# A change to a kernel

A Trainium2 kernel in raw Bass. Each change is traced through the code before it is run; then its result is given, and at the end why.

## The inputs

From the reference program:

~~~python
kernel_name = 'mk_flamingo_gated_d2_seqx_r8_2ea24b'
~~~

The reference program's inputs, by name, type and shape:

~~~text
x: float32 [32, 56, 128]
ctx_768: float32 [32, 1500, 96]
g_xattn: float32 [2]
g_ffn: float32 [2]
L0_xattn_ln1_g: float32 [128]
L0_xattn_ln1_b: float32 [128]
L0_xattn_ln2_g: float32 [96]
L0_xattn_ln2_b: float32 [96]
L0_xattn_Wq: float32 [128, 128]
L0_xattn_bq: float32 [128]
L0_xattn_Wk: float32 [96, 128]
L0_xattn_bk: float32 [128]
L0_xattn_Wv: float32 [96, 128]
L0_xattn_bv: float32 [128]
L0_xattn_Wo: float32 [128, 128]
L0_xattn_bo: float32 [128]
L0_ffn_k0: bool [256, 512]
L0_ffn_k1: bool [512, 512]
L0_ffn_k2: bool [512, 128]
L0_ffn_s0: float32 []
L0_ffn_s1: float32 []
L0_ffn_s2: float32 []
L1_xattn_Wq: float32 [128, 1024]
L1_xattn_Wk: float32 [96, 1024]
L1_xattn_Wv: float32 [96, 1024]
L1_xattn_Wo: float32 [1024, 128]
L1_xattn_bo: float32 [128]
L1_ffn_gate_kernel: float32 [128, 16]
L1_ffn_gate_bias: float32 [16]
L1_ffn_w_gate: float32 [16, 128, 64]
L1_ffn_w_up: float32 [16, 128, 64]
L1_ffn_w_down: float32 [16, 64, 128]
L1_ffn_sw_gate: float32 [128, 128]
L1_ffn_sw_up: float32 [128, 128]
L1_ffn_sw_down: float32 [128, 128]
~~~

## The kernel

This version passes the check below. Parts that the changes do not touch are left out, as marked.

~~~python
import concourse.bass as bass
from concourse import mybir
from contextlib import ExitStack
def flamingo_two_layer_kernel(nc, a, out):
    fp32, bf16, fp16, u8 = mybir.dt.float32, mybir.dt.bfloat16, mybir.dt.float16, mybir.dt.uint8
    ALU = mybir.AluOpType
    ACT = mybir.ActivationFunctionType
    AX = mybir.AxisListType
    NB, S, D = a["x"].shape
    NK, C = a["ctx_768"].shape[1:]
    C1 = C + 1
    TOK = NB * S
    G = 4
    GT = TOK // G
    GB = NB // G
    J = 12
    KP = NK // J
    H, DH = 16, 64
    HH = H // 2
    HQ = HH * S
    E0 = a["L0_xattn_Wq"].shape[1]
    MT = 112
    NT = GT // MT
    KC = NK // 3
    FF = a["L0_ffn_k1"].shape[0]
    FT = FF // 128
    NE = a["L1_ffn_w_gate"].shape[0]
    ME = a["L1_ffn_w_gate"].shape[2]
    NP = NE // 2
    EPS = 1e-05
    NGATE = 27
    MAXAT = [(0, 1), (2,), (3, 4), (5,), (6, 7), (8,), (9, 10), (11,), (), (), (), ()]
    ORDER = [NP] + list(range(NP))
    UN = 2 * J
    NATW = C1 + 1
    ctx = ExitStack()
    with ctx:
        def sb(name, shape, dt=fp32):
            return ctx.enter_context(nc.sbuf_tensor(name, shape, dt))
        def sem(name):
            return ctx.enter_context(nc.semaphore(name))
        def wait(eng, s, value):
            if not isinstance(value, int) or value > 0:
                eng.wait_ge(s, value)
        ps = ctx.enter_context(nc.psum_tensor("ps", [128, 8, 512], fp32))
        def bank16(n, dt):
            return ps[:, n, :].bitcast(dt)
        AU = sb("AU", [128, NB, 2, HQ])
        AUhi = AU[:, :, :, :].bitcast(bf16)
# ... lines 50 to 57 left out
        def carver(flat, at):
            pos = [at]
            def carve(words, dt=fp32, rows=128):
                v = flat[0:rows, pos[0]:pos[0] + words]
                pos[0] += words
                return v if dt == fp32 else v.bitcast(dt)
            return carve
        carve = carver(work[:, :], 0)
        raw = [carve(J * C, rows=KP) for _ in range(2)]
        nat_hi = [carve(J * NATW // 2, bf16, KP).rearrange("p (j c) -> p j c", j=J) for _ in range(2)]
        nat_lo = [carve(J * NATW // 2, fp16, KP).rearrange("p (j c) -> p j c", j=J) for _ in range(2)]
        T_hi = [carve(J * 64, bf16).rearrange("p (j k) -> p j k", j=J) for _ in range(2)]
        T_lo = [carve(J * 64, fp16).rearrange("p (j k) -> p j k", j=J) for _ in range(2)]
        P = [carve(HQ, rows=KP) for _ in range(4)]
# ... lines 72 to 85 left out
        SLOT = 2 * HQ
# ... lines 87 to 100 left out
        A0_hi = carve((TOK + 128) // 2, bf16)
        A0_lo = carve((TOK + 128) // 2, fp16)
# ... lines 103 to 143 left out
        mx = sb("mx", [MT, NT, 3])
        mneg = sb("mneg", [MT, NT], bf16)
        mx0 = sb("mx0", [S, 3])
        mneg0 = sb("mneg0", [128, 1], bf16)
        names = """w_in pass const prep_pe prep_ev prep_misc gates
            ln_mean ln_xc ln_sq ln_var ln_ve ln_rs ln_bc ln_xn
            x1 q0 qT a0 a0hi a0lo
            stA smA rsA x2 natA_hi natA_lo fillA fevA maxA redA negA mtA rowA qkA expA ploA pvA uA
# ... lines 152 to 156 left out
        s_rawC = [sem(f"s_rawC{n}") for n in range(2)]
# ... lines 158 to 184 left out
        NL = 16 * (len(loads) + len(loads2))
# ... lines 186 to 190 left out
            def load_a(b, k):
                wait(eng, s["natA_lo"], b - 1)
                eng.dma_start(raw[k], ctx_v[b]).then_inc(s_rawA[k], 16)
# ... lines 194 to 203 left out
            def load_c(b, k):
                wait(eng, s["natC_lo"], b - 1)
                eng.dma_start(raw[k], ctx_v[b]).then_inc(s_rawC[k], 16)
# ... lines 207 to 223 left out
        def _(eng):
# ... lines 225 to 228 left out
            for t in (idf, idb, idh):
                eng.memset(t[:, :], 0.0).then_inc(s["const"], 1)
                n += 1
            eng.memset(lower[:, :, :], 1.0).then_inc(s["const"], 1)
            eng.memset(spread[:, :], 0.0).then_inc(s["const"], 1)
            for k in range(2):
                eng.memset(nat_hi[k][:, :, C:C1], 1.0).then_inc(s["const"], 1)
                eng.memset(nat_lo[k][:, :, C:C1], 0.0).then_inc(s["const"], 1)
                eng.memset(T_hi[k], 0.0).then_inc(s["const"], 1)
                eng.memset(T_lo[k], 0.0).then_inc(s["const"], 1)
            eng.memset(mneg0[:, :], 0.0).then_inc(s["const"], 1)
            eng.memset(A0_hi[:, TOK:TOK + 128], 0.0).then_inc(s["const"], 1)
            n += 1 + 1 + 8 + 2
            eng.wait_ge(s["const"], n)
            for t in (idf, idb, idh):
                eng.affine_select(out=t[:, :], in_=t[:, :], compare_op=ALU.not_equal, fill=1.0,
                                  base=0, pattern=[[-1, 128]], channel_multiplier=1).then_inc(s["const"], 1)
            eng.affine_select(out=spread[:, :], in_=spread[:, :], compare_op=ALU.not_equal, fill=1.0,
                              base=-C, pattern=[[0, C]], channel_multiplier=1).then_inc(s["const"], 1)
            eng.affine_select(out=lower[:, :, :], in_=lower[:, :, :], compare_op=ALU.is_ge, fill=0.0,
                              base=-1, pattern=[[1, NE], [-1, NE]], channel_multiplier=0)\
               .then_inc(s["const"], 1)
            def ln_power(n):
                eng.wait_ge(s["ln_ve"], n + 1)
                eng.tensor_tensor(rstd[:, :], rstd[:, :], nhalf[0:MT, :].to_broadcast([MT, NT]), ALU.pow)\
                   .then_inc(s["ln_rs"], 1)
# ... lines 255 to 257 left out
            def rstd_a(b):
                eng.wait_ge(s["smA"], 7 * b + 7)
                eng.tensor_tensor(sm[:, 4, :], sm[:, 4, :], nhalf[0:KP, :].to_broadcast([KP, J]), ALU.pow).then_inc(s["rsA"], 1)
            def split(b, k, hi, lo):
                src = raw[k].rearrange("p (j c) -> p j c", j=J)
                eng.sem_inc(s["pass"], 1)
                eng.tensor_copy(nat_hi[k][:, :, 0:C], src).then_inc(hi, 1)
                eng.wait_ge(hi, b + 1)
                eng.tensor_tensor(nat_lo[k][:, :, 0:C], src, nat_hi[k][:, :, 0:C], ALU.subtract)\
                   .then_inc(lo, 1)
            def prep_a(b, k):
                rstd_a(b)
                eng.wait_ge(s["x2"], b + 1)
                wait(eng, s["pvA"], b - 1)
                split(b, k, s["natA_hi"], s["natA_lo"])
            prep_a(0, 0)
            prep_a(1, 1)
            with eng.Fori(1, NB // 2) as i:
# ... lines 276 to 281 left out
                   .then_inc(s["zrow"], 1)
                eng.wait_ge(s["zrow"], g + 1)
                ln_power(2 * G + 2 * g + 1)
            def prep_c(b, k):
                eng.wait_ge(s_rawC[k], 16 * (b // 2) + 16 if isinstance(b, int) else b * 8 + (16 - 8 * k))
                wait(eng, s["pvC"], UN * (b - 1))
                split(b, k, s["natC_hi"], s["natC_lo"])
            eng.wait_ge(s["pvA"], NB)
            prep_c(0, 0)
            prep_c(1, 1)
            with eng.Fori(1, NB // 2) as i:
                for k in range(2):
                    prep_c(2 * i + k, k)
            eng.wait_ge(s["pvC"], UN * NB)
            eng.memset(pairsel, 1.0).then_inc(s["sel"], 1)
            eng.wait_ge(s["sel"], 1)
# ... lines 298 to 308 left out
        def _(eng):
            for dst, src in loads2:
                eng.dma_start(dst, src).then_inc(s["w_in"], 16)
            eng.wait_ge(s["w_in"], NL)
            eng.activation(rows[:, 0:4], rows[:, 0:4], ACT.Tanh).then_inc(s["gates"], 1)
            def ln_square(n):
                eng.wait_ge(s["ln_xc"], n + 1)
                eng.activation(sqv[:, :], xc[:, :], ACT.Square).then_inc(s["ln_sq"], 1)
            with eng.Fori(0, G) as g:
# ... lines 318 to 322 left out
                eng.activation(A0_hi[0:C1, bass.ds(g * GT, GT)], ps[0:C1, 3, 0:GT], ACT.Copy)\
                   .then_inc(s["a0hi"], 1)
            def fill_evac(src_bank, q, k, sig):
                T, dt = (T_hi, bf16) if q < 2 else (T_lo, fp16)
                src = bank16(src_bank, dt)[0:C1, 0:6 * 128].rearrange("p (j k) -> p j k", j=6)
                eng.activation(T[k][0:C1, 6 * (q % 2):6 * (q % 2) + 6, 0:KP], src[:, :, 0:KP], ACT.Copy)\
                   .then_inc(sig, 1)
            def fills_a(b, k):
                for q in range(4):
                    eng.wait_ge(s["fillA"], 4 * b + q + 1)
                    fill_evac((4, 7)[q % 2], q, k, s["fevA"])
            def body_a(b, k, more):
                for u in range(2):
                    eng.wait_ge(s["qkA"], 2 * b + u + 1)
                    wait(eng, s["pvA"], b - 1)
                    slot = 2 * k + u
                    eng.activation(P[slot][:, 0:6 * S], ps[0:KP, u, 0:6 * S], ACT.Exp).then_inc(s["expA"], 1)
                if more:
                    fills_a(b + 1, 1 - k)
                eng.wait_ge(s["pvA"], b + 1)
                eng.activation(U0[:, bass.ds(b * S, S)], ps[0:C1, 3, 0:S], ACT.Copy).then_inc(s["uA"], 1)
            fills_a(0, 0)
            body_a(0, 0, True)
            body_a(1, 1, True)
            with eng.Fori(1, NB // 2 - 1) as i:
                for k in range(2):
                    body_a(2 * i + k, k, True)
            body_a(NB - 2, 0, True)
            body_a(NB - 1, 1, False)
            with eng.Fori(0, G) as g:
                eng.wait_ge(s["oB"], g + 1)
                eng.activation(qT[:, :], ps[:, 2, 0:GT], ACT.Identity, bias=bvA[:, :]).then_inc(s["oTB"], 1)
# ... lines 355 to 370 left out
            def u_evac(b, h):
                eng.wait_ge(s["pvC"], UN * b + J * (h + 1))
                eng.activation(AU[0:C1, b, h, :], ps[0:C1, 3 + h, 0:HQ], ACT.Copy).then_inc(s["uC"], 1)
            def body_c(b, k, first, last):
                for u in range(UN):
                    slot = u % 4
                    eng.wait_ge(s["qkC"], UN * b + u + 1)
                    wait(eng, s["pvC"], UN * b + u - 3)
                    eng.activation(P[slot][:, :], ps[0:KP, u % 3, 0:HQ], ACT.Exp).then_inc(s["expC"], 1)
                    if u == 2 and not first:
                        u_evac(b - 1, 1)
                    if u == J + 2:
                        u_evac(b, 0)
                    if 6 <= u < 10 and not last:
                        q = u - 6
                        eng.wait_ge(s["fillC"], 4 * (b + 1) + q + 1)
                        fill_evac(7, q, 1 - k, s["fevC"])
            for q in range(4):
                eng.wait_ge(s["fillC"], q + 1)
                fill_evac(7, q, 0, s["fevC"])
            body_c(0, 0, True, False)
# ... lines 392 to 396 left out
            with eng.Fori(0, G) as g:
# ... lines 398 to 400 left out
                eng.wait_ge(s["lg"], g + 1)
                eng.activation(gw["e1"], ps[0:MT, 6, 0:NT * NE], ACT.Exp, scale=-1.0).then_inc(s["ge"], 1)
                for i in range(NP + 1):
                    eng.wait_ge(s["gu"], (NP + 1) * g + i + 1)
# ... lines 405 to 411 left out
        def _(eng):
            eng.wait_ge(s["w_in"], NL)
            ev = [0]
            def take():
                eng.wait_ge(s["prep_pe"], ev[0] + 1)
                ev[0] += 1
                return ps[:, ev[0] % 2, :]
            for t in range(4):
                n = min(4, 14 - 4 * t)
                eng.tensor_copy(xT[:, 512 * t:512 * t + 128 * n], take()[:, 0:128 * n]).then_inc(s["prep_ev"], 1)
            eng.tensor_copy(sc[:, :], take()[:, 0:7 + NE]).then_inc(s["prep_ev"], 1)
            eng.tensor_tensor(bvA[:, :], take()[:, 0:1], bv0, ALU.add).then_inc(s["prep_ev"], 1)
            eng.tensor_scalar(wvA[:, :], wv0[:, :], cols[0:C, 2:3], None, ALU.mult).then_inc(s["prep_misc"], 1)
# ... lines 425 to 427 left out
            eng.tensor_scalar(wk0[:, :], wk0[:, :], cols[0:C, 2:3], None, ALU.mult).then_inc(s["prep_misc"], 1)
# ... lines 429 to 433 left out
                    eng.tensor_copy(dst[:, 4 * t:4 * t + 4, :], v[:, :, 0:width]).then_inc(s["prep_ev"], 1)
# ... lines 435 to 442 left out
                eng.tensor_copy(Nh[:, h0:h0 + 7:2, :], v).then_inc(s["prep_ev"], 1)
            eng.tensor_tensor(w0[:, :], k0u[:, 0, :], k0u[:, 1, :], ALU.subtract).then_inc(s["prep_misc"], 1)
            eng.tensor_scalar(w1[:, :, :], k1u, 2.0, -1.0, ALU.mult, ALU.add).then_inc(s["prep_misc"], 1)
            eng.tensor_scalar(w2[:, :, :], k2u, 2.0, -1.0, ALU.mult, ALU.add).then_inc(s["prep_misc"], 1)
            eng.wait_ge(s["prep_ev"], 5)
            eng.tensor_scalar(sx[:, 0:1], sc[:, 4:5], 4.0, None, ALU.mult).then_inc(s["prep_misc"], 1)
            eng.tensor_scalar(sx[:, 1:2], sc[:, 5:6], 2.0, None, ALU.mult).then_inc(s["prep_misc"], 1)
            eng.tensor_tensor(sx[:, 2:3], sc[:, 2:3], sc[:, 6:7], ALU.mult).then_inc(s["prep_misc"], 1)
            eng.wait_ge(s["prep_ev"], ev[0])
            eng.wait_ge(s["prep_misc"], 8)
            def layer_norm(n, src):
                eng.wait_ge(s["ln_mean"], n + 1)
                eng.tensor_tensor(xc[:, :], src, ps[:, 0, 0:GT], ALU.subtract).then_inc(s["ln_xc"], 1)
                eng.wait_ge(s["ln_var"], n + 1)
                eng.tensor_scalar(rstd[:, :], ps[0:MT, 1, 0:NT], EPS, None, ALU.add).then_inc(s["ln_ve"], 1)
                eng.wait_ge(s["ln_bc"], n + 1)
                eng.tensor_tensor(xn[:, :], xc[:, :], ps[:, 0, 0:GT], ALU.mult).then_inc(s["ln_xn"], 1)
                eng.wait_ge(s["ln_xn"], n + 1)
# ... lines 461 to 469 left out
            def stats(b, k):
                eng.wait_ge(s_rawA[k], 16 * (b // 2) + 16 if isinstance(b, int) else b * 8 + (16 - 8 * k))
                src = raw[k].rearrange("p (j c) -> p j c", j=J)
                for j in range(J):
                    eng.bn_stats(st[:, j, :], src[:, j, :]).then_inc(s["stA"], 1)
                eng.wait_ge(s["stA"], J * b + J)
                eng.tensor_tensor(sm[:, 0, :], st[:, :, 1], st[:, :, 4], ALU.add).then_inc(s["smA"], 1)
                eng.tensor_tensor(sm[:, 1, :], st[:, :, 1], st[:, :, 4], ALU.subtract).then_inc(s["smA"], 1)
                eng.tensor_tensor(sm[:, 2, :], st[:, :, 2], st[:, :, 5], ALU.add).then_inc(s["smA"], 1)
                eng.wait_ge(s["smA"], 7 * b + 3)
                eng.scalar_tensor_tensor(sm[:, 3, :], sm[:, 1, :], 0.25, sm[:, 1, :], ALU.mult, ALU.mult)\
                   .then_inc(s["smA"], 1)
                eng.tensor_scalar(sm[:, 4, :], sm[:, 2, :], 1.0 / C, EPS, ALU.mult, ALU.add)\
                   .then_inc(s["smA"], 1)
                eng.tensor_scalar(sm[:, 0, :], sm[:, 0, :], 0.5, None, ALU.mult).then_inc(s["smA"], 1)
                eng.wait_ge(s["smA"], 7 * b + 6)
                eng.tensor_tensor(sm[:, 4, :], sm[:, 4, :], sm[:, 3, :], ALU.add).then_inc(s["smA"], 1)
            def normalise(b, k):
                src = raw[k].rearrange("p (j c) -> p j c", j=J)
                eng.wait_ge(s["rsA"], b + 1)
                for j in range(J):
                    ins = eng.tensor_scalar(src[:, j, :], src[:, j, :], sm[:, 0, j:j + 1], sm[:, 4, j:j + 1],
                                            ALU.subtract, ALU.mult)
                ins.then_inc(s["x2"], 1)
            def maxima_a(b):
                for c in range(3):
                    eng.wait_ge(s["maxA"], 3 * b + c + 1)
                    eng.tensor_reduce(mx0[:, c:c + 1], ps[0:S, 5 + c % 2, 0:KC], AX.X, ALU.max)\
                       .then_inc(s["redA"], 1)
                eng.wait_ge(s["redA"], 3 * b + 3)
                wait(eng, s["mtA"], b)
                eng.tensor_reduce(mneg0[0:S, :], mx0[:, :], AX.X, ALU.max, negate=True).then_inc(s["negA"], 1)
            def row_a(b):
                eng.wait_ge(s["mtA"], b + 1)
                row = A0_hi[C:C1, bass.ds(b * S, S)]
                eng.tensor_tensor(row, bank16(2, bf16)[0:1, 0:S], row, ALU.add).then_inc(s["rowA"], 1)
            def body_a(b, k, more1, more2):
                if more2:
                    stats(b + 2, k)
                for u in range(2):
                    slot = 2 * k + u
                    eng.wait_ge(s["expA"], 2 * b + u + 1)
                    eng.tensor_tensor(P_lo[slot][:, 0:6 * S], P[slot][:, 0:6 * S],
                                      P[slot].bitcast(bf16)[:, 1:12 * S:2], ALU.subtract).then_inc(s["ploA"], 1)
                if more1:
                    maxima_a(b + 1)
                if more2:
                    normalise(b + 2, k)
                if more1:
                    row_a(b + 1)
            stats(0, 0)
            normalise(0, 0)
            stats(1, 1)
            normalise(1, 1)
            maxima_a(0)
            row_a(0)
            body_a(0, 0, True, True)
# ... lines 527 to 534 left out
            with eng.Fori(0, G) as g:
                cs = bass.ds(g * GT, GT)
                eng.wait_ge(s["bcB"], g + 1)
                eng.tensor_tensor(xc[0:C, :], U0[0:C, cs], ps[0:C, 0, 0:GT], ALU.mult).then_inc(s["unB"], 1)
                eng.wait_ge(s["ybB"], g + 1)
                eng.scalar_tensor_tensor(xT[:, cs], yb[:, :], sc[:, 0:1], xT[:, cs], ALU.mult, ALU.add)\
# ... lines 541 to 558 left out
                for h in range(H):
# ... lines 560 to 562 left out
                    eng.tensor_tensor(AUlo[0:C, bs, h // HH, HQ + at:HQ + at + S],
                                      ps[0:C, h % 4, 0:GT].rearrange("p (b q) -> p b q", b=GB),
                                      AUhi[0:C, bs, h // HH, at:at + S], ALU.subtract).then_inc(s["alo"], 1)
            def maximum(g, n):
                eng.wait_ge(s["maxC"], J * g + n + 1)
                eng.tensor_reduce(mx[:, n // 3, n % 3:n % 3 + 1], ps[0:MT, 5 + n % 2, 0:KC], AX.X, ALU.max)\
                   .then_inc(s["redC"], 1)
            def negate(g):
                eng.wait_ge(s["redC"], J * g + J)
                wait(eng, s["mtC"], g)
                eng.tensor_reduce(mneg[:, :], mx[:, :, :], AX.X, ALU.max, negate=True).then_inc(s["negC"], 1)
            def row_c(g, b, h):
                eng.wait_ge(s["mtC"], g + 1)
                eng.tensor_copy(AUhi[C:C1, b, h, 0:HQ], bank16(5, bf16)[0:1, 0:HQ]).then_inc(s["rowC"], 1)
            def body_c(b, k, last):
                for u in range(UN):
                    slot = u % 4
                    eng.wait_ge(s["expC"], UN * b + u + 1)
                    eng.tensor_tensor(P_lo[slot][:, :], P[slot][:, :], P[slot].bitcast(bf16)[:, 1:2 * HQ:2],
                                      ALU.subtract).then_inc(s["ploC"], 1)
                    h, j = u // J, u % J
                    if h == 1 and last:
                        continue
                    for n in MAXAT[j]:
                        maximum(2 * b + h + 1, n)
                    if j == 7:
                        negate(2 * b + h + 1)
                    if j == 9:
                        row_c(2 * b + h + 1, b + h, 1 - h)
            eng.wait_ge(s["zrow"], G)
            for n in range(J):
                maximum(0, n)
            negate(0)
            row_c(0, 0, 0)
            body_c(0, 0, False)
            with eng.Fori(0, NB // 2 - 1) as i:
                body_c(2 * i + 1, 1, False)
                body_c(2 * i + 2, 0, False)
            body_c(NB - 1, 1, True)
            def link(n):
                eng.wait_ge(s["gate"], n)
            eng.wait_ge(s["sumD"], 16)
            eng.reciprocal(recip[:, :], recip[:, :]).then_inc(s["recD"], 1)
            with eng.Fori(0, G) as g:
# ... lines 607 to 624 left out
                n = [0]
                def done(ins):
                    n[0] += 1
                    ins.then_inc(s["gate"], 1)
                    eng.wait_ge(s["gate"], n0 + n[0])
                te = lambda t: t.rearrange("p (t e) -> p t e", t=NT)
# ... lines 631 to 635 left out
                def ranks(v, rank, k, m):
                    v = v.rearrange("p (k m) -> p k m", k=k)
                    sh = [MT, k, m, m]
                    other = v.unsqueeze(2).to_broadcast(sh)
                    own = v.unsqueeze(3).to_broadcast(sh)
                    gt = gw["gt"][:, 0:k * m * m].rearrange("p (k e j) -> p k e j", k=k, e=m)
                    eq = gw["eq"][:, 0:k * m * m].rearrange("p (k e j) -> p k e j", k=k, e=m)
                    done(eng.tensor_tensor(gt, other, own, ALU.is_gt))
                    done(eng.tensor_tensor(eq, other, own, ALU.is_equal))
                    done(eng.tensor_tensor(eq, eq, lower[:, 0:m, 0:m].unsqueeze(1).to_broadcast(sh), ALU.mult))
                    done(eng.tensor_tensor(gt, gt, eq, ALU.add))
                    done(eng.tensor_reduce(rank.rearrange("p (k m) -> p k m", k=k), gt, AX.X, ALU.add))
# ... lines 648 to 687 left out
        def _(eng):
# ... lines 689 to 691 left out
            def give():
                n[0] += 1
                wait(eng, s["prep_ev"], n[0] - 2)
                return ps[:, n[0] % 2, :]
# ... lines 696 to 727 left out
            def layer_norm(n, src):
                eng.matmul(ps[:, 0, 0:GT], mean_w[:, :], src, start=True, stop=True).then_inc(s["ln_mean"], 1)
                eng.wait_ge(s["ln_sq"], n + 1)
                for t in range(NT):
                    mm = eng.matmul(ps[0:MT, 1, t:t + 1], sqv[:, MT * t:MT * t + MT], mean_w[:, 0:1],
                                    start=True, stop=True)
                mm.then_inc(s["ln_var"], 1)
                eng.wait_ge(s["ln_rs"], n + 1)
                for t in range(NT):
                    mm = eng.matmul(ps[:, 0, MT * t:MT * t + MT], rstd[:, t:t + 1].to_broadcast([MT, 128]),
                                    idf[0:MT, 0:MT], start=True, stop=True)
                mm.then_inc(s["ln_bc"], 1)
            with eng.Fori(0, G) as g:
                layer_norm(2 * g, xT[:, bass.ds(g * GT, GT)])
# ... lines 742 to 747 left out
                eng.wait_ge(s["a0lo"], g + 1)
            def fill(dst_bank, q, k, sig):
                src, ident, dt = (nat_hi[k], idb, bf16) if q < 2 else (nat_lo[k], idh, fp16)
                dst = bank16(dst_bank, dt)
                for i in range(6):
                    mm = eng.transpose(dst[0:C1, 128 * i:128 * i + KP], src[:, 6 * (q % 2) + i, 0:C1],
                                       ident[0:KP, 0:KP])
                mm.then_inc(sig, 1)
            def scores(dst, T, j, hi, lo, sig):
                eng.matmul(dst, T_hi[T][0:C1, j, :], hi, start=True, stop=False)
                eng.matmul(dst, T_lo[T][0:C1, j, :], hi, start=False, stop=False)
                mm = eng.matmul(dst, T_hi[T][0:C1, j, :], lo, start=False, stop=True)
                if sig is not None:
                    mm.then_inc(sig, 1)
            def values(dst, k, j, slot, c0, width, sig):
                hi = P[slot].bitcast(bf16)[:, 2 * c0 + 1:2 * (c0 + width):2]
                eng.matmul(dst, nat_hi[k][:, j, 0:C1], hi, start=(j == 0), stop=False)
                eng.matmul(dst, nat_lo[k][:, j, 0:C1], hi, start=False, stop=False)
                mm = eng.matmul(dst, nat_hi[k][:, j, 0:C1], P_lo[slot][:, c0:c0 + width], start=False,
                                stop=(j == J - 1))
                if sig is not None:
                    mm.then_inc(sig, 1)
            def fills_a(b, k):
                for q in range(4):
                    if q % 2 == 0:
                        eng.wait_ge(s["natA_hi" if q == 0 else "natA_lo"], b + 1)
                    wait(eng, s["fevA"], 4 * b + q - 1)
                    fill((4, 7)[q % 2], q, k, s["fillA"])
            def maxima_a(b, k):
                eng.wait_ge(s["fevA"], 4 * b + 2)
                for c in range(3):
                    wait(eng, s["redA"], 3 * b + max(c - 1, 0))
                    eng.matmul(ps[:, 5 + c % 2, 0:KC], A0_hi[0:C1, bass.ds(b * S, 128)],
                               T_hi[k][0:C1, 4 * c:4 * c + 4, 0:KP], start=True, stop=True).then_inc(s["maxA"], 1)
            def shift_a(b):
                eng.wait_ge(s["negA"], b + 1)
                wait(eng, s["rowA"], b)
                eng.transpose(bank16(2, bf16)[0:1, 0:128], mneg0[:, :], idb[:, :]).then_inc(s["mtA"], 1)
            def body_a(b, k, more):
                eng.wait_ge(s["rowA"], b + 1)
                eng.wait_ge(s["fevA"], 4 * b + 4)
                for u in range(2):
                    wait(eng, s["expA"], 2 * b + u - 1)
                    for i in range(6):
                        cs = bass.ds(b * S, S)
                        scores(ps[:, u, S * i:S * i + S], k, 6 * u + i, A0_hi[0:C1, cs], A0_lo[0:C1, cs],
                               s["qkA"] if i == 5 else None)
                if more:
                    fills_a(b + 1, 1 - k)
                    maxima_a(b + 1, 1 - k)
                wait(eng, s["uA"], b)
                for j in range(J):
                    if j % 6 == 0:
                        eng.wait_ge(s["ploA"], 2 * b + j // 6 + 1)
                    values(ps[0:C1, 3, 0:S], k, j, 2 * k + j // 6, S * (j % 6), S, s["pvA"] if j == J - 1 else None)
                if more:
                    shift_a(b + 1)
            eng.wait_ge(s["a0lo"], G)
            fills_a(0, 0)
            maxima_a(0, 0)
            shift_a(0)
            body_a(0, 0, True)
            body_a(1, 1, True)
# ... lines 811 to 816 left out
            with eng.Fori(0, G) as g:
# ... lines 818 to 826 left out
                for m in range(FT):
                    w = w0[:, 128 * m:128 * m + 128]
                    eng.matmul(ps[:, m, 0:GT], w, xh[:, :], start=True, stop=False)
                    eng.matmul(ps[:, m, 0:GT], w, xl[:, :], start=False, stop=True).then_inc(s["h1"], 1)
                for m in range(FT):
                    for k in range(FT):
# ... lines 833 to 837 left out
                        mm = eng.matmul(ps[:, 4 + m, 0:GT], w, hlo[:, k, :], start=False, stop=(k == FT - 1))
                    mm.then_inc(s["h2"], 1)
                for k in range(FT):
                    eng.wait_ge(s["hlo"], 2 * FT * g + FT + k + 1)
                    eng.matmul(ps[:, 0, 0:GT], w2[:, k, :], hf[:, k, :].bitcast(bf16)[:, 1:2 * GT:2],
                               start=(k == 0), stop=False)
                    mm = eng.matmul(ps[:, 0, 0:GT], w2[:, k, :], hlo[:, k, :], start=False, stop=(k == FT - 1))
                mm.then_inc(s["h3"], 1)
                eng.wait_ge(s["xB"], 2 * g + 2)
                layer_norm(2 * G + 2 * g + 1, xT[:, bass.ds(g * GT, GT)])
# ... lines 848 to 853 left out
                eng.wait_ge(s["alo"], H * g + H)
            def fill_c(b, q, k):
                if q % 2 == 0:
                    eng.wait_ge(s["natC_hi" if q == 0 else "natC_lo"], b + 1)
                wait(eng, s["fevC"], 4 * b + q)
                fill(7, q, k, s["fillC"])
            def maximum(b, h, k, n):
                g = 2 * b + h
                if n == 0:
                    wait(eng, s["rowC"], g)
                    eng.wait_ge(s["fevC"], 4 * b + 2)
                wait(eng, s["redC"], J * g + n - 1)
                t, c = n // 3, n % 3
                eng.matmul(ps[0:MT, 5 + n % 2, 0:KC], AUhi[0:C, b, h, MT * t:MT * t + MT],
                           T_hi[k][0:C, 4 * c:4 * c + 4, 0:KP], start=True, stop=True).then_inc(s["maxC"], 1)
            def shift_c(g):
                eng.wait_ge(s["negC"], g + 1)
                for t in range(NT):
                    mm = eng.transpose(bank16(5, bf16)[0:1, MT * t:MT * t + MT], mneg[:, t:t + 1],
                                       idb[0:MT, 0:MT])
                mm.then_inc(s["mtC"], 1)
            def qk(b, k, u):
                h, j = u // J, u % J
                if j == 0:
                    eng.wait_ge(s["rowC"], 2 * b + h + 1)
                    eng.wait_ge(s["fevC"], 4 * b + 4)
                wait(eng, s["expC"], UN * b + u - 2)
                scores(ps[:, u % 3, 0:HQ], k, j, AUhi[0:C1, b, h, 0:HQ], AUlo[0:C1, b, h, HQ:2 * HQ], s["qkC"])
            def body_c(b, k, last):
                for u in range(UN):
                    h, j = u // J, u % J
                    if u + 2 < UN:
                        qk(b, k, u + 2)
                    elif not last:
                        qk(b + 1, 1 - k, u + 2 - UN)
                    if h == 0 or not last:
                        for n in MAXAT[j]:
                            maximum(b + h, 1 - h, (k + h) % 2, n)
                    if j == 0:
                        wait(eng, s["uC"], 2 * b + h - 1)
                    eng.wait_ge(s["ploC"], UN * b + u + 1)
                    values(ps[0:C1, 3 + h, 0:HQ], k, j, u % 4, 0, HQ, s["pvC"])
                    if 4 <= u < 8 and not last:
                        fill_c(b + 1, u - 4, 1 - k)
                    if j == 8 and (h == 0 or not last):
                        shift_c(2 * b + h + 1)
            eng.wait_ge(s["alo"], H * G)
            for q in range(4):
                fill_c(0, q, 0)
            for n in range(J):
                maximum(0, 0, 0, n)
            shift_c(0)
            qk(0, 0, 0)
            qk(0, 0, 1)
            body_c(0, 0, False)
            with eng.Fori(0, NB // 2 - 1) as i:
                body_c(2 * i + 1, 1, False)
# ... lines 911 to 914 left out
            with eng.Fori(0, G) as g:
                def spread_row(h):
                    if h >= 2:
                        eng.wait_ge(s["unD"], H * g + h - 1)
                    at = (h % HH) * S
                    eng.matmul(ps[0:C, h % 2, 0:GT], spread[:, :],
                               AU[0:C1, bass.ds(g * GB, GB), h // HH, at:at + S], start=True, stop=True)\
                       .then_inc(s["bcD"], 1)
                spread_row(0)
                for h in range(H):
# ... lines 925 to 927 left out
                    mm = eng.matmul(ps[:, 4, 0:GT], Nh[:, h, :], un[h % 2][0:C, :], start=(h == 0), stop=(h == H - 1))
                    mm.then_inc(s["yh"], 1)
                eng.wait_ge(s["xD"], g + 1)
                layer_norm(4 * G + g, xT[:, bass.ds(g * GT, GT)])
                eng.wait_ge(s["ln_xn"], 4 * G + g + 1)
                for t in range(NT):
                    mm = eng.matmul(ps[0:MT, 6, NE * t:NE * t + NE], xn[:, MT * t:MT * t + MT], gk[:, :],
                                    start=True, stop=True)
                mm.then_inc(s["lg"], 1)
                def gate_up(i):
                    m, p = (NP + 1) * g + i, ORDER[i]
                    if i >= 2:
                        eng.wait_ge(s["moe"], m - 1)
                    wgp = wg[:, 2 * p:2 * p + 2, :].rearrange("d e m -> d (e m)") if p < NP else sg[:, :]
                    wup = wu[:, 2 * p:2 * p + 2, :].rearrange("d e m -> d (e m)") if p < NP else su[:, :]
                    eng.matmul(ps[:, 3 * (i % 2), 0:GT], wgp, xn[:, :], start=True, stop=True)
                    eng.matmul(ps[:, 3 * (i % 2) + 1, 0:GT], wup, xn[:, :], start=True, stop=True)\
                       .then_inc(s["gu"], 1)
                def weights(i):
                    eng.wait_ge(s["cTs"], g + 1)
                    eng.matmul(ps[:, 3 * (i % 2) + 2, 0:GT], pairsel[:, ORDER[i], :], combT, start=True, stop=True)\
                       .then_inc(s["cw"], 1)
# ... lines 950 to 970 left out
_INS = ['x', 'ctx_768', 'g_xattn', 'g_ffn', 'L0_xattn_ln1_g', 'L0_xattn_ln1_b', 'L0_xattn_ln2_g',
# ... lines 972 to 976 left out
_SHAPE = (32, 56, 128)
def kernel(**inputs):
# ... lines 979 to 984 left out
    for name in _INS:
# ... lines 986 to 989 left out
        args[name] = nc.dram_tensor(f"in_{name}_dram", v.shape, _mybir.dt.from_np(v.dtype),
                                    kind="ExternalInput").ap()
    out = nc.dram_tensor("out_0_dram", _SHAPE, _mybir.dt.float32, kind="ExternalOutput").ap()
# ... lines 993 to 996 left out
~~~

## The check

Each version is built for the chip and then run in the instruction-level simulator with its race detector on. The run must end, and the outputs must be finite and agree with the reference within bounds. A version can fail by a data race, a semaphore race, a deadlock, NaN or inf, wrong values, a read of memory that it has not written, or a refusal by the build. The simulator fills memory that was never written with NaN and refuses most reads of bytes that still belong to an earlier tile.

## Change 1, to the kernel above

~~~diff
--- before.py
+++ after.py
@@ -29,7 +29,11 @@
     NP = NE // 2
     EPS = 1e-05
     NGATE = 27
-    MAXAT = [(0, 1), (2,), (3, 4), (5,), (6, 7), (8,), (9, 10), (11,), (), (), (), ()]
+    FILL_AT = (4, 5, 11, 12)
+    FILL_EVAC = (7, 8, 14, 15)
+    LEAD = 3
+    ROW_AT = 8
+    AHEAD = 7
     ORDER = [NP] + list(range(NP))
     UN = 2 * J
     NATW = C1 + 1
@@ -145,7 +149,7 @@
         mneg = sb("mneg", [MT, NT], bf16)
         mx0 = sb("mx0", [S, 3])
         mneg0 = sb("mneg0", [128, 1], bf16)
-        names = """w_in pass const prep_pe prep_ev prep_misc gates
+        names = """w_in const prep_pe prep_ev prep_misc gates
             ln_mean ln_xc ln_sq ln_var ln_ve ln_rs ln_bc ln_xn
             x1 q0 qT a0 a0hi a0lo
             stA smA rsA x2 natA_hi natA_lo fillA fevA maxA redA negA mtA rowA qkA expA ploA pvA uA
@@ -258,18 +262,14 @@
             def rstd_a(b):
                 eng.wait_ge(s["smA"], 7 * b + 7)
                 eng.tensor_tensor(sm[:, 4, :], sm[:, 4, :], nhalf[0:KP, :].to_broadcast([KP, J]), ALU.pow).then_inc(s["rsA"], 1)
-            def split(b, k, hi, lo):
+            def low_part(b, k, hi, lo):
                 src = raw[k].rearrange("p (j c) -> p j c", j=J)
-                eng.sem_inc(s["pass"], 1)
-                eng.tensor_copy(nat_hi[k][:, :, 0:C], src).then_inc(hi, 1)
                 eng.wait_ge(hi, b + 1)
                 eng.tensor_tensor(nat_lo[k][:, :, 0:C], src, nat_hi[k][:, :, 0:C], ALU.subtract)\
                    .then_inc(lo, 1)
             def prep_a(b, k):
                 rstd_a(b)
-                eng.wait_ge(s["x2"], b + 1)
-                wait(eng, s["pvA"], b - 1)
-                split(b, k, s["natA_hi"], s["natA_lo"])
+                low_part(b, k, s["natA_hi"], s["natA_lo"])
             prep_a(0, 0)
             prep_a(1, 1)
             with eng.Fori(1, NB // 2) as i:
@@ -282,16 +282,11 @@
                    .then_inc(s["zrow"], 1)
                 eng.wait_ge(s["zrow"], g + 1)
                 ln_power(2 * G + 2 * g + 1)
-            def prep_c(b, k):
-                eng.wait_ge(s_rawC[k], 16 * (b // 2) + 16 if isinstance(b, int) else b * 8 + (16 - 8 * k))
-                wait(eng, s["pvC"], UN * (b - 1))
-                split(b, k, s["natC_hi"], s["natC_lo"])
-            eng.wait_ge(s["pvA"], NB)
-            prep_c(0, 0)
-            prep_c(1, 1)
+            low_part(0, 0, s["natC_hi"], s["natC_lo"])
+            low_part(1, 1, s["natC_hi"], s["natC_lo"])
             with eng.Fori(1, NB // 2) as i:
                 for k in range(2):
-                    prep_c(2 * i + k, k)
+                    low_part(2 * i + k, k, s["natC_hi"], s["natC_lo"])
             eng.wait_ge(s["pvC"], UN * NB)
             eng.memset(pairsel, 1.0).then_inc(s["sel"], 1)
             eng.wait_ge(s["sel"], 1)
@@ -327,28 +322,40 @@
                 src = bank16(src_bank, dt)[0:C1, 0:6 * 128].rearrange("p (j k) -> p j k", j=6)
                 eng.activation(T[k][0:C1, 6 * (q % 2):6 * (q % 2) + 6, 0:KP], src[:, :, 0:KP], ACT.Copy)\
                    .then_inc(sig, 1)
-            def fills_a(b, k):
-                for q in range(4):
-                    eng.wait_ge(s["fillA"], 4 * b + q + 1)
-                    fill_evac((4, 7)[q % 2], q, k, s["fevA"])
-            def body_a(b, k, more):
+            def high_part(k, sig):
+                eng.activation(nat_hi[k][:, :, 0:C], raw[k].rearrange("p (j c) -> p j c", j=J), ACT.Copy)\
+                   .then_inc(sig, 1)
+            def fill_a(b, k, q):
+                eng.wait_ge(s["fillA"], 4 * b + q + 1)
+                fill_evac((4, 7)[q % 2], q, k, s["fevA"])
+            def high_a(b, k):
+                eng.wait_ge(s["x2"], b + 1)
+                wait(eng, s["pvA"], b - 1)
+                high_part(k, s["natA_hi"])
+            def body_a(b, k, more1, more2):
                 for u in range(2):
                     eng.wait_ge(s["qkA"], 2 * b + u + 1)
                     wait(eng, s["pvA"], b - 1)
                     slot = 2 * k + u
                     eng.activation(P[slot][:, 0:6 * S], ps[0:KP, u, 0:6 * S], ACT.Exp).then_inc(s["expA"], 1)
-                if more:
-                    fills_a(b + 1, 1 - k)
+                if more1:
+                    for q in range(4):
+                        fill_a(b + 1, 1 - k, q)
                 eng.wait_ge(s["pvA"], b + 1)
                 eng.activation(U0[:, bass.ds(b * S, S)], ps[0:C1, 3, 0:S], ACT.Copy).then_inc(s["uA"], 1)
-            fills_a(0, 0)
-            body_a(0, 0, True)
-            body_a(1, 1, True)
+                if more2:
+                    high_a(b + 2, k)
+            high_a(0, 0)
+            high_a(1, 1)
+            for q in range(4):
+                fill_a(0, 0, q)
+            body_a(0, 0, True, True)
+            body_a(1, 1, True, True)
             with eng.Fori(1, NB // 2 - 1) as i:
                 for k in range(2):
-                    body_a(2 * i + k, k, True)
-            body_a(NB - 2, 0, True)
-            body_a(NB - 1, 1, False)
+                    body_a(2 * i + k, k, True, True)
+            body_a(NB - 2, 0, True, False)
+            body_a(NB - 1, 1, False, False)
             with eng.Fori(0, G) as g:
                 eng.wait_ge(s["oB"], g + 1)
                 eng.activation(qT[:, :], ps[:, 2, 0:GT], ACT.Identity, bias=bvA[:, :]).then_inc(s["oTB"], 1)
@@ -371,20 +378,28 @@
             def u_evac(b, h):
                 eng.wait_ge(s["pvC"], UN * b + J * (h + 1))
                 eng.activation(AU[0:C1, b, h, :], ps[0:C1, 3 + h, 0:HQ], ACT.Copy).then_inc(s["uC"], 1)
+            def high_c(b, k):
+                eng.wait_ge(s_rawC[k], 16 * (b // 2) + 16 if isinstance(b, int) else b * 8 + (16 - 8 * k))
+                wait(eng, s["pvC"], UN * (b - 1))
+                high_part(k, s["natC_hi"])
             def body_c(b, k, first, last):
                 for u in range(UN):
                     slot = u % 4
                     eng.wait_ge(s["qkC"], UN * b + u + 1)
                     wait(eng, s["pvC"], UN * b + u - 3)
                     eng.activation(P[slot][:, :], ps[0:KP, u % 3, 0:HQ], ACT.Exp).then_inc(s["expC"], 1)
-                    if u == 2 and not first:
+                    if u == LEAD and not first:
                         u_evac(b - 1, 1)
-                    if u == J + 2:
+                        if not last:
+                            high_c(b + 1, 1 - k)
+                    if u == J + LEAD:
                         u_evac(b, 0)
-                    if 6 <= u < 10 and not last:
-                        q = u - 6
+                    if u in FILL_EVAC and not last:
+                        q = FILL_EVAC.index(u)
                         eng.wait_ge(s["fillC"], 4 * (b + 1) + q + 1)
                         fill_evac(7, q, 1 - k, s["fevC"])
+            high_c(0, 0)
+            high_c(1, 1)
             for q in range(4):
                 eng.wait_ge(s["fillC"], q + 1)
                 fill_evac(7, q, 0, s["fevC"])
@@ -484,13 +499,15 @@
                 eng.tensor_scalar(sm[:, 0, :], sm[:, 0, :], 0.5, None, ALU.mult).then_inc(s["smA"], 1)
                 eng.wait_ge(s["smA"], 7 * b + 6)
                 eng.tensor_tensor(sm[:, 4, :], sm[:, 4, :], sm[:, 3, :], ALU.add).then_inc(s["smA"], 1)
-            def normalise(b, k):
+            def normalise(b, k, chunks):
                 src = raw[k].rearrange("p (j c) -> p j c", j=J)
-                eng.wait_ge(s["rsA"], b + 1)
-                for j in range(J):
+                if chunks[0] == 0:
+                    eng.wait_ge(s["rsA"], b + 1)
+                for j in chunks:
                     ins = eng.tensor_scalar(src[:, j, :], src[:, j, :], sm[:, 0, j:j + 1], sm[:, 4, j:j + 1],
                                             ALU.subtract, ALU.mult)
-                ins.then_inc(s["x2"], 1)
+                if chunks[-1] == J - 1:
+                    ins.then_inc(s["x2"], 1)
             def maxima_a(b):
                 for c in range(3):
                     eng.wait_ge(s["maxA"], 3 * b + c + 1)
@@ -514,13 +531,15 @@
                 if more1:
                     maxima_a(b + 1)
                 if more2:
-                    normalise(b + 2, k)
+                    normalise(b + 2, k, range(0, J // 2))
                 if more1:
                     row_a(b + 1)
+                if more2:
+                    normalise(b + 2, k, range(J // 2, J))
             stats(0, 0)
-            normalise(0, 0)
+            normalise(0, 0, range(J))
             stats(1, 1)
-            normalise(1, 1)
+            normalise(1, 1, range(J))
             maxima_a(0)
             row_a(0)
             body_a(0, 0, True, True)
@@ -563,37 +582,38 @@
                     eng.tensor_tensor(AUlo[0:C, bs, h // HH, HQ + at:HQ + at + S],
                                       ps[0:C, h % 4, 0:GT].rearrange("p (b q) -> p b q", b=GB),
                                       AUhi[0:C, bs, h // HH, at:at + S], ALU.subtract).then_inc(s["alo"], 1)
-            def maximum(g, n):
-                eng.wait_ge(s["maxC"], J * g + n + 1)
-                eng.tensor_reduce(mx[:, n // 3, n % 3:n % 3 + 1], ps[0:MT, 5 + n % 2, 0:KC], AX.X, ALU.max)\
+            def maximum(b, n):
+                t, c = n // 3 % NT, n % 3
+                eng.wait_ge(s["maxC"], UN * b + n + 1)
+                eng.tensor_reduce(mx[:, t, c:c + 1], ps[0:MT, 5 + n % 2, 0:KC], AX.X, ALU.max)\
                    .then_inc(s["redC"], 1)
-            def negate(g):
-                eng.wait_ge(s["redC"], J * g + J)
-                wait(eng, s["mtC"], g)
-                eng.tensor_reduce(mneg[:, :], mx[:, :, :], AX.X, ALU.max, negate=True).then_inc(s["negC"], 1)
-            def row_c(g, b, h):
-                eng.wait_ge(s["mtC"], g + 1)
-                eng.tensor_copy(AUhi[C:C1, b, h, 0:HQ], bank16(5, bf16)[0:1, 0:HQ]).then_inc(s["rowC"], 1)
+                if n % J == J - 1:
+                    g = 2 * b + n // J
+                    eng.wait_ge(s["redC"], UN * b + n + 1)
+                    wait(eng, s["mtC"], g)
+                    eng.tensor_reduce(mneg[:, :], mx[:, :, :], AX.X, ALU.max, negate=True).then_inc(s["negC"], 1)
+            def row_c(b, h):
+                eng.wait_ge(s["mtC"], 2 * b + h + 1)
+                eng.tensor_copy(AUhi[C:C1, b, h, 0:HQ], bank16(7, bf16)[0:1, 0:HQ]).then_inc(s["rowC"], 1)
             def body_c(b, k, last):
                 for u in range(UN):
                     slot = u % 4
+                    if u == ROW_AT:
+                        row_c(b, 1)
+                    if u == ROW_AT + J and not last:
+                        row_c(b + 1, 0)
                     eng.wait_ge(s["expC"], UN * b + u + 1)
                     eng.tensor_tensor(P_lo[slot][:, :], P[slot][:, :], P[slot].bitcast(bf16)[:, 1:2 * HQ:2],
                                       ALU.subtract).then_inc(s["ploC"], 1)
-                    h, j = u // J, u % J
-                    if h == 1 and last:
-                        continue
-                    for n in MAXAT[j]:
-                        maximum(2 * b + h + 1, n)
-                    if j == 7:
-                        negate(2 * b + h + 1)
-                    if j == 9:
-                        row_c(2 * b + h + 1, b + h, 1 - h)
+                    if u < AHEAD:
+                        maximum(b, UN - AHEAD + u)
+                    elif not last:
+                        maximum(b + 1, u - AHEAD)
             eng.wait_ge(s["zrow"], G)
-            for n in range(J):
+            for n in range(UN - AHEAD):
                 maximum(0, n)
-            negate(0)
-            row_c(0, 0, 0)
+                if n == J - 1:
+                    row_c(0, 0)
             body_c(0, 0, False)
             with eng.Fori(0, NB // 2 - 1) as i:
                 body_c(2 * i + 1, 1, False)
@@ -767,44 +787,55 @@
                                 stop=(j == J - 1))
                 if sig is not None:
                     mm.then_inc(sig, 1)
-            def fills_a(b, k):
-                for q in range(4):
-                    if q % 2 == 0:
-                        eng.wait_ge(s["natA_hi" if q == 0 else "natA_lo"], b + 1)
-                    wait(eng, s["fevA"], 4 * b + q - 1)
-                    fill((4, 7)[q % 2], q, k, s["fillA"])
-            def maxima_a(b, k):
-                eng.wait_ge(s["fevA"], 4 * b + 2)
-                for c in range(3):
-                    wait(eng, s["redA"], 3 * b + max(c - 1, 0))
-                    eng.matmul(ps[:, 5 + c % 2, 0:KC], A0_hi[0:C1, bass.ds(b * S, 128)],
-                               T_hi[k][0:C1, 4 * c:4 * c + 4, 0:KP], start=True, stop=True).then_inc(s["maxA"], 1)
+            def fill_a(b, k, q):
+                eng.wait_ge(s["natA_hi" if q < 2 else "natA_lo"], b + 1)
+                wait(eng, s["fevA"], 4 * b + q - 1)
+                fill((4, 7)[q % 2], q, k, s["fillA"])
+            def maximum_a(b, k, c):
+                eng.wait_ge(s["fevA"], 4 * b + (1 if c == 0 else 2))
+                wait(eng, s["redA"], 3 * b + max(c - 1, 0))
+                eng.matmul(ps[:, 5 + c % 2, 0:KC], A0_hi[0:C1, bass.ds(b * S, 128)],
+                           T_hi[k][0:C1, 4 * c:4 * c + 4, 0:KP], start=True, stop=True).then_inc(s["maxA"], 1)
             def shift_a(b):
                 eng.wait_ge(s["negA"], b + 1)
                 wait(eng, s["rowA"], b)
                 eng.transpose(bank16(2, bf16)[0:1, 0:128], mneg0[:, :], idb[:, :]).then_inc(s["mtA"], 1)
+            def scores_a(b, k, u):
+                wait(eng, s["expA"], 2 * b + u - 1)
+                for i in range(6):
+                    cs = bass.ds(b * S, S)
+                    scores(ps[:, u, S * i:S * i + S], k, 6 * u + i, A0_hi[0:C1, cs], A0_lo[0:C1, cs],
+                           s["qkA"] if i == 5 else None)
+            def values_a(b, k, u):
+                if u == 0:
+                    wait(eng, s["uA"], b)
+                eng.wait_ge(s["ploA"], 2 * b + u + 1)
+                for i in range(6):
+                    values(ps[0:C1, 3, 0:S], k, 6 * u + i, 2 * k + u, S * i, S,
+                           s["pvA"] if 6 * u + i == J - 1 else None)
             def body_a(b, k, more):
                 eng.wait_ge(s["rowA"], b + 1)
                 eng.wait_ge(s["fevA"], 4 * b + 4)
-                for u in range(2):
-                    wait(eng, s["expA"], 2 * b + u - 1)
-                    for i in range(6):
-                        cs = bass.ds(b * S, S)
-                        scores(ps[:, u, S * i:S * i + S], k, 6 * u + i, A0_hi[0:C1, cs], A0_lo[0:C1, cs],
-                               s["qkA"] if i == 5 else None)
+                scores_a(b, k, 0)
+                scores_a(b, k, 1)
                 if more:
-                    fills_a(b + 1, 1 - k)
-                    maxima_a(b + 1, 1 - k)
-                wait(eng, s["uA"], b)
-                for j in range(J):
-                    if j % 6 == 0:
-                        eng.wait_ge(s["ploA"], 2 * b + j // 6 + 1)
-                    values(ps[0:C1, 3, 0:S], k, j, 2 * k + j // 6, S * (j % 6), S, s["pvA"] if j == J - 1 else None)
+                    fill_a(b + 1, 1 - k, 0)
+                    fill_a(b + 1, 1 - k, 1)
+                values_a(b, k, 0)
                 if more:
+                    maximum_a(b + 1, 1 - k, 0)
+                    maximum_a(b + 1, 1 - k, 1)
+                values_a(b, k, 1)
+                if more:
+                    maximum_a(b + 1, 1 - k, 2)
+                    fill_a(b + 1, 1 - k, 2)
+                    fill_a(b + 1, 1 - k, 3)
                     shift_a(b + 1)
             eng.wait_ge(s["a0lo"], G)
-            fills_a(0, 0)
-            maxima_a(0, 0)
+            for q in range(4):
+                fill_a(0, 0, q)
+            for c in range(3):
+                maximum_a(0, 0, c)
             shift_a(0)
             body_a(0, 0, True)
             body_a(1, 1, True)
@@ -857,19 +888,19 @@
                     eng.wait_ge(s["natC_hi" if q == 0 else "natC_lo"], b + 1)
                 wait(eng, s["fevC"], 4 * b + q)
                 fill(7, q, k, s["fillC"])
-            def maximum(b, h, k, n):
-                g = 2 * b + h
+            def maximum(b, k, n):
+                h, t, c = n // J, n // 3 % NT, n % 3
                 if n == 0:
-                    wait(eng, s["rowC"], g)
                     eng.wait_ge(s["fevC"], 4 * b + 2)
-                wait(eng, s["redC"], J * g + n - 1)
-                t, c = n // 3, n % 3
+                wait(eng, s["redC"], UN * b + n - 1)
                 eng.matmul(ps[0:MT, 5 + n % 2, 0:KC], AUhi[0:C, b, h, MT * t:MT * t + MT],
                            T_hi[k][0:C, 4 * c:4 * c + 4, 0:KP], start=True, stop=True).then_inc(s["maxC"], 1)
-            def shift_c(g):
+            def shift_c(b, h, filled):
+                g = 2 * b + h
                 eng.wait_ge(s["negC"], g + 1)
+                eng.wait_ge(s["fevC"], filled)
                 for t in range(NT):
-                    mm = eng.transpose(bank16(5, bf16)[0:1, MT * t:MT * t + MT], mneg[:, t:t + 1],
+                    mm = eng.transpose(bank16(7, bf16)[0:1, MT * t:MT * t + MT], mneg[:, t:t + 1],
                                        idb[0:MT, 0:MT])
                 mm.then_inc(s["mtC"], 1)
             def qk(b, k, u):
@@ -882,29 +913,33 @@
             def body_c(b, k, last):
                 for u in range(UN):
                     h, j = u // J, u % J
-                    if u + 2 < UN:
-                        qk(b, k, u + 2)
+                    if u + LEAD < UN:
+                        qk(b, k, u + LEAD)
                     elif not last:
-                        qk(b + 1, 1 - k, u + 2 - UN)
-                    if h == 0 or not last:
-                        for n in MAXAT[j]:
-                            maximum(b + h, 1 - h, (k + h) % 2, n)
+                        qk(b + 1, 1 - k, u + LEAD - UN)
+                    if u < AHEAD:
+                        maximum(b, k, UN - AHEAD + u)
+                    elif not last:
+                        maximum(b + 1, 1 - k, u - AHEAD)
                     if j == 0:
                         wait(eng, s["uC"], 2 * b + h - 1)
                     eng.wait_ge(s["ploC"], UN * b + u + 1)
                     values(ps[0:C1, 3 + h, 0:HQ], k, j, u % 4, 0, HQ, s["pvC"])
-                    if 4 <= u < 8 and not last:
-                        fill_c(b + 1, u - 4, 1 - k)
-                    if j == 8 and (h == 0 or not last):
-                        shift_c(2 * b + h + 1)
+                    if u in FILL_AT and not last:
+                        fill_c(b + 1, FILL_AT.index(u), 1 - k)
+                    if u == ROW_AT - 1:
+                        shift_c(b, 1, 4 * b + (4 if last else 6))
+                    if u == ROW_AT + J - 1 and not last:
+                        shift_c(b + 1, 0, 4 * b + 8)
             eng.wait_ge(s["alo"], H * G)
             for q in range(4):
                 fill_c(0, q, 0)
-            for n in range(J):
-                maximum(0, 0, 0, n)
-            shift_c(0)
-            qk(0, 0, 0)
-            qk(0, 0, 1)
+            for n in range(UN - AHEAD):
+                maximum(0, 0, n)
+                if n == J - 1:
+                    shift_c(0, 0, 4)
+            for u in range(LEAD):
+                qk(0, 0, u)
             body_c(0, 0, False)
             with eng.Fori(0, NB // 2 - 1) as i:
                 body_c(2 * i + 1, 1, False)
~~~

### Trace

1. Hunks in order.
 - Constants: `MAXAT` becomes `FILL_AT`, `FILL_EVAC`, `LEAD = 3`, `ROW_AT = 8`, `AHEAD = 7`.
 - Names: semaphore `pass` is dropped.
 - Pool: `split` becomes `low_part`. The hi copy and the waits on `x2`, `pvA`, `s_rawC` and `pvC` go.
 - ACT: `high_part`, `high_a`, `high_c` write `nat_hi`. `u_evac` moves to u=3 and 15, evacuation of bank 7 to u=7, 8, 14, 15.
 - DVE: `normalise` is cut in halves around `row_a`; maxima run over n=0..23 per b; `row_c` reads bank 7 instead of 5.
 - PE phase A: fills, maxima and values interleave. PE phase C: `qk` leads by 3, maxima by 7; `shift_c` writes bank 7.

2. Waits removed from Pool. `low_part` keeps `eng.wait_ge(hi, b + 1)`. ACT raises `hi` only after `x2 >= b+1` and `pvA >= b-1` in phase A, or `s_rawC` and `pvC >= UN*(b-1)` in phase C. Old readers of `nat_lo[k]` and the writer of `raw[k]` are therefore ordered through ACT. The old `pvA >= NB` before phase C is covered too, since ACT's last `body_a` waits `pvA >= b + 1` with b=NB-1 before `high_c(0, 0)`.

3. Can a DMA refill `raw` under ACT's read? `load_a` and `load_c` wait for `natX_lo >= b-1`. The low part of batch b-2 starts after the hi increment, which comes at the end of ACT's read. Ordered.

4. The ones column. PE transposes `nat_hi[:, :, 0:C1]`, whose column C comes from Pool's memset, while `natA_hi` is now an ACT signal. The chain is `const` wait on Pool, `rsA`, DVE `normalise`, `x2`, ACT, PE. Ordered. That column is printed as written only once and is still needed in phase C, so a middle-phase buffer over `nat_hi` would have broken the passing version. New operands: ACT reads fp32 SBUF and writes bf16 SBUF, which is legal.

5. Phase A start. DVE normalises 0 after `rsA >= 1`. Pool then waits `natA_hi >= 1`, which ACT gives after `x2 >= 1`. Pool's `rstd_a(1)` follows, then `x2 = 2`, then `high_a(1, 1)`. No cycle.

6. Phase A middle, body b. PE fills q0 and q1 of b+1 need `natA_hi >= b+2`, given at the end of ACT body b-1, which needs `x2 >= b+2`. DVE gives that in its body b-1, after `row_a(b)`, after PE's `shift_a(b)` at the end of PE body b-1. Everything there is earlier.
 DVE body b: `normalise(b+2)` needs Pool's `rstd_a(b+2)`, behind `low_part(b+1)`, behind that same `natA_hi = b+2`. No cycle.
 ACT's q2 evacuation needs PE past `values_a(b, k, 1)`, needing `ploA = 2b+2`. DVE issues that before `maxima_a(b+1)`, and ACT's two exps are already issued. It advances.
 At the end, more2 is false on ACT for NB-2 and NB-1, so `high_a` covers 0..31.

7. Phase A data. Maximum c=0 reads j 0..3 after `fevA >= 4b+1`; q0 covers j 0..5. c=1 reads j 4..7 after two evacuations. Banks: scores 0 and 1, shift 2, values 3, fills 4 and 7, maxima 5 and 6. The accumulation in bank 3 is split in two, but nothing else starts a group there. Fill q waits for `4b+q-1` evacuations, so its bank is free. The second half of `normalise` carries `x2`; VectorE's queue is strict FIFO and the `rsA` wait sits in the first half.

8. Phase C bank 7 is the riskiest sharing: PE fills, ACT evacuates, PE shifts, DVE reads. Does a fill overwrite the row before DVE reads it? The shift at u=7 is read by `row_c(b, 1)` at DVE u=8. The next fill is u=11; at u=9 PE runs `qk(b, k, 12)`, whose j==0 wait is `rowC >= 2b+2`. Exactly enough. The shift at u=19 is read at u=20; `qk(b+1, 1-k, 0)` at u=21 waits `rowC >= 2b+3`, before the fill at u=4. In the preamble `qk(0, 0, 0)` waits `rowC >= 1`.
 Does a shift overwrite an unevacuated fill? At u=7 it waits `4b+6`, i.e. q0 and q1 of b+1; at u=19 `4b+8`; in the last body `4b+4`; in the preamble 4. All match.

9. Deadlock at PE u=7. `maximum(b+1, 1-k, 0)` waits `fevC >= 4b+6`, from ACT u=8. ACT u=8 needs qk(8) (PE u=5), `pvC >= 24b+5` (values 4) and fill q1 (PE u=5). All precede. Fill q3 at u=12 needs ACT u=14: qk(14) is issued at PE u=11, `pvC >= 24b+11` is values 10, and fill q2 ends u=11. ACT u=15 then needs `pvC >= 24b+12` for `u_evac(b, 0)`, met at PE u=11.
 At u=3 ACT waits for `pvC >= 24b`, the end of the earlier body; PE's `qk(b, k, 3)` follows that. PE u=4 fill waits `natC_hi >= b+2`, given at ACT u=3 (or before the loop when b=0).

10. Lead 3 with three score banks: qk(u) waits `expC >= 24b+u-2`, meaning exp u-3 is finished in that bank. P slots: exp(u) waits values(u-4).

11. Maxima counts. PE n waits `redC >= 24b+n-1`, so n-2 is reduced in bank 5+n%2; n=0 waits index 22 of the earlier b, also bank 5. PE and DVE use the same order: 17 in the preamble (n=0..16), then 17..23 at u=0..6, then b+1 from 0. n=11 falls at u=18 and n=23 at u=6, one step before their shifts at u=19 and u=7. `negate` waits `mtC >= 2b+h` before rewriting `mneg`. The removed `rowC` wait at n==0 guarded bank 5 against the shift row, which has left bank 5; the matmul itself reads `AUhi[0:C]`, not row C.

12. Overwrites. `T[1-k]` at ACT u=7: the last readers, maxima of b-1 and qk of b-1, precede the fill on PE. `nat_hi[1-k]` at u=3: `pvC >= 24b` is waited. `u_evac(b, 0)` overwrites `AU[b, 0]` after values 11, past its scores and maxima. `s_rawC` for b=2: 2*8+16 = 32, the second load; b=3: 24+8 = 32. Right. `high_c` covers 0, 1, then 2..31.

13. The hidden call lines keep signatures that still match (`body_a` on DVE, `body_a` and `body_c` on PE, `body_c` on ACT). Whether an unseen line names `pass` cannot be told; the printed uses are all removed.

14. Weighing: no fault found. The riskiest access is `shift_c` and `row_c` in bank 7 amid the fills, closed by `eng.wait_ge(s["fevC"], filled)` and the `rowC` wait in `qk`. The remaining doubt is unseen lines and register use in the loops. The forecast is a pass.

Verdict before the run: it passes the check (chance of passing: 88 in 100).

### Result

The version failed with a data race.

~~~text
RaceCondition: Single-core race (core 0)
WRITE(mx) without proper synchronization with prior op READ(mx) which is DVE instruction #1453, but this WRITE is only synchronized with DVE instructions through #1452.
Prior Instruction I-2246 : DVE TensorReduce wait:S[s_mtC]>=1 out=[dt.bfloat16@mneg_set:[[4, 112], [1, 4]]] in=[dt.float32@mx_set:[[12, 112], [3, 4], [1, 3]]] op=AluOpType.max axis=AxisListType.X negate=True  update:S[s_negC]++1
Current Instruction I-2250 : DVE TensorReduce wait:S[s_maxC]>=25 out=[dt.float32@mx_set:[[12, 112], [1, 1]]] in=[dt.float32@ps_set+2560:[[4096, 112], [1, 500]]] op=AluOpType.max axis=AxisListType.X  update:S[s_redC]++1
~~~

## Trying a fix

The message names two VectorE instructions. The prior one, #1453, waits `s[mtC]>=1` and reads all of `mx`: it is the negating reduce after n=23 of b=0. The current one waits `s[maxC]>=25`, so it is n=0 of b=1 and rewrites `mx[:, 0, 0:1]`. Its order reaches only #1452. PE's maximum waits on `redC`, which the negating reduce does not raise. Formerly `row_c`, with its `mtC` wait, stood before the next group's maxima; `elif not last: maximum(b + 1, u - AHEAD)` now starts them at u=7, before `row_c` at u=8. The pair u=18 and u=19 (n=11, n=12) has the same gap. A repair must wait for the earlier group's `negC` before each group's first write; inside `maximum` one place serves both halves and keeps the lead.

~~~diff
--- before.py
+++ after.py
@@ -585,4 +585,6 @@
             def maximum(b, n):
                 t, c = n // 3 % NT, n % 3
+                if n % J == 0:
+                    wait(eng, s["negC"], 2 * b + n // J)
                 eng.wait_ge(s["maxC"], UN * b + n + 1)
                 eng.tensor_reduce(mx[:, t, c:c + 1], ps[0:MT, 5 + n % 2, 0:KC], AX.X, ALU.max)\
~~~

Before group g=2b+n//J starts, g negating reduces have been issued, so `negC>=g` is reachable and covers the last read of `mx`. The count is 1 at n=12 of b=0 and 2 at n=0 of b=1; for g=0 no wait is emitted. The awaited reduce needs only an earlier `mtC`, so no cycle forms. The remaining risk is a second race in the reordered phases or an unseen line, which seems smaller than the chance of a pass. Chance of passing: 86 in 100.

The patched version passed the check.

The run confirms the order on `mx` and shows no second fault; the patched version was not run on a chip. The patch cures the fault. At n=12 of b=0 the wait is redundant, since `row_c(0, 0)` already waits on `mtC`. The cause's "must wait for the earlier group's `negC`" is too strict: `mtC`, which follows `negC`, also gives the order. The forecast's "needs only an earlier `mtC`" omits `redC`.

## Why change 1 failed

Issue order on the VectorE queue is not synchronization under the check's rule, which the message applies. Before the change, `row_c` at j==9, with its `mtC` wait, protected `mx`. Whether a chip is harmed is unsettled: the Trainium skill's VectorE page measures stale same-engine reads after writes, not this case. Harm looks unlikely, since 500 elements are reduced before the write.

The trace in hindsight. Step 11 went wrong. It wrote that "n=11 falls at u=18 and n=23 at u=6, one step before their shifts at u=19 and u=7" and checked the guard on `mneg`, but never asked who next writes `mx`, the negation's input.

Step 11 did list one removed wait, `rowC` at n==0, and closed it for bank 5 and for row C of `AUhi`, not for `mx`. The ordering that the old placement of `row_c` gave to `mx` on DVE was not listed.

Step 14's "no fault found" falls with step 11. Step 1's "maxima by 7" is a miscount too, though harmless: at trip u the maximum is number u + 17 of the b in hand, a lead of `UN - AHEAD` = 17, as the 17 maxima of the preamble in step 11 show. The patched version keeps that lead.

To carry over. When a change moves a wait, or the accesses around it, in a software-pipelined loop, list every pair of conflicting accesses that the old position ordered, pairs on one engine included, here the next write of `mx` after the negation. For such a pair on the VectorE queue the check asks that the later instruction come after a wait that follows the earlier one's completion, directly or through another engine's semaphore, or after an explicit drain.
